# A change to a kernel

A Trainium2 kernel in Tile. Each change is traced through the code before it is run; then its result is given, and at the end why.

## The inputs

From the reference program:

~~~python
kernel_name = 'mk_gnn_preln_d1_gnn_r8_98e71b'
_drawn_inputs = setup_inputs
def setup_inputs(seed: int=0):
    np.random.seed(seed)
    _w = jnp.asarray
    def _rec_inputs():
        import jax
        import jax.numpy as jnp
        _gk = jax.random.key(seed)
        x = -0.0005121 + 1.001 * jax.random.normal(jax.random.fold_in(_gk, 1), (12500, 64), jnp.float32)
        _s = jax.random.randint(jax.random.fold_in(_gk, 2), (100000,), 0, 12500, jnp.int32)
        _d = jax.random.randint(jax.random.fold_in(_gk, 3), (100000,), 0, 12500, jnp.int32)
        _loop = jnp.arange(12500, dtype=jnp.int32)
        src = jnp.concatenate([_s, _d, _loop])
        dst = jnp.concatenate([_d, _s, _loop])
        _o = jnp.argsort(dst, stable=True)
        src = src[_o]
        dst = dst[_o]
        edge_weight1 = jax.random.uniform(jax.random.fold_in(_gk, 12), (212500, 1), jnp.float32, 0.0, 0.999999)
        return (x, src, dst, edge_weight1)
    x, src, dst, edge_weight1 = _rec_inputs()
    def _L0_gnn_setup():
        import jax, jax.numpy as jnp
        import numpy as np
        N_NODES = 6250
        N_EDGES = 100000
        NODE_NF = 64
        HIDDEN_NF = 128
        def _linear_params(key, fan_in, fan_out):
            kw, kb = jax.random.split(key)
            bound = 1.0 / np.sqrt(fan_in)
            W = jax.random.uniform(kw, (fan_in, fan_out), minval=-bound, maxval=bound, dtype=jnp.float32)
            b = jax.random.uniform(kb, (fan_out,), minval=-bound, maxval=bound, dtype=jnp.float32)
            return (W, b)
        key = jax.random.key(seed)
        ks = jax.random.split(key, 8)
        h = jax.random.normal(ks[0], (N_NODES, NODE_NF), dtype=jnp.float32)
        row = jax.random.randint(ks[1], (N_EDGES,), 0, N_NODES)
        col = jax.random.randint(ks[2], (N_EDGES,), 0, N_NODES)
        dist = jax.random.uniform(ks[3], (N_EDGES, 1), dtype=jnp.float32)
        eW1, eb1 = _linear_params(ks[4], 2 * NODE_NF + 1, HIDDEN_NF)
        eW2, eb2 = _linear_params(ks[5], HIDDEN_NF, HIDDEN_NF)
        nW1, nb1 = _linear_params(ks[6], HIDDEN_NF + NODE_NF, HIDDEN_NF)
        nW2, nb2 = _linear_params(ks[7], HIDDEN_NF, NODE_NF)
        return {'h': h, 'row': row, 'col': col, 'dist': dist, 'eW1': eW1, 'eb1': eb1, 'eW2': eW2, 'eb2': eb2, 'nW1': nW1, 'nb1': nb1, 'nW2': nW2, 'nb2': nb2}
    _L0_gnn_all = _L0_gnn_setup()
    _L0_gnn_in = {k: v for k, v in _L0_gnn_all.items() if k in ('eW1', 'eb1', 'eW2', 'eb2', 'nW1', 'nb1', 'nW2', 'nb2')}
    del _L0_gnn_all
    return {'x': x, 'src': src, 'dst': dst, 'edge_weight1': edge_weight1, 'L0_gnn_eW1': _L0_gnn_in['eW1'], 'L0_gnn_eb1': _L0_gnn_in['eb1'], 'L0_gnn_eW2': _L0_gnn_in['eW2'], 'L0_gnn_eb2': _L0_gnn_in['eb2'], 'L0_gnn_nW1': _L0_gnn_in['nW1'], 'L0_gnn_nb1': _L0_gnn_in['nb1'], 'L0_gnn_nW2': _L0_gnn_in['nW2'], 'L0_gnn_nb2': _L0_gnn_in['nb2']}
def setup_inputs(seed=0):
    import zlib
    import numpy as np
    out = dict(_drawn_inputs(seed))
    spreads = {}
    factors = {'edge_weight1': 43.543, 'L0_gnn_eb1': 2.706, 'L0_gnn_nb1': 4.602}
    for name, (base, spread) in spreads.items():
        noise = np.random.default_rng([zlib.crc32(name.encode()), seed]).standard_normal(out[name].shape)
        drawn = base * np.exp(spread * noise) if base else spread * noise
        out[name] = jnp.asarray(drawn.astype(out[name].dtype))
    for name, factor in factors.items():
        out[name] = (out[name] * factor).astype(out[name].dtype)
    return out
~~~

## The kernel

This version passes the check below. Parts that the changes do not touch are left out, as marked.

~~~python
import itertools
from contextlib import ExitStack
import concourse.bass as bass
import concourse.tile as tile
from concourse import mybir
from concourse._compat import with_exitstack
from concourse.masks import make_identity
F32 = mybir.dt.float32
F16 = mybir.dt.float16
BF16 = mybir.dt.bfloat16
I32 = mybir.dt.int32
AF = mybir.ActivationFunctionType
OP = mybir.AluOpType
AX = mybir.AxisListType
PSUM = bass.MemoryType.PSUM
DRAM = bass.MemoryType.DRAM
P = 128
L = 125
WL = 30
STEP = 15
SPAN = 7 * STEP + WL
FRONT = 16
FEW = 12
NQR = 4
BLK = 1024
QR = BLK // NQR
TB = BLK // P
PAIR = 2 * BLK
BEYOND = 20
G = 4
W = 144
EPS = 1e-5
LEVELS = [(1, 18, 0), (1, 32, 0), (2, 58, 32), (2, 79, 96), (2, 101, 96), (2, 123, 96), (2, 145, 96), (2, 165, 128)]
LEVELS += [(1, 184, 0), (1, 194, 32), (1, 202, 96), (1, 208, 128)]
ENDS = [P * sum(n for n, _, _ in LEVELS[: w + 1]) for w in range(len(LEVELS))]
SURE = [end - spare for end, (_, _, spare) in zip(ENDS, LEVELS)]
ROWS = ENDS[-1]
CAP = ROWS // P
FIRST = 4
ZP, ZB = 96, 5
FILL0, FILL_EACH, FILL_LATE = 22, 2, 8
AFTER = mybir.DependencyInfo(mybir.DependencyClass.Sync, mybir.DependencyReason.DATA)
def rows_of(ap, parts):
    return bass.AP(tensor=ap.tensor, offset=ap.offset, ap=[[0, parts], [1, ap.shape[-1]]])
@with_exitstack
def tile_gnn(ctx: ExitStack, tc: tile.TileContext, x, src, dst, ew, eW1, eb1, eW2, eb2, nW1, nb1, nW2, nb2, out):
    nc = tc.nc
    N, D = x.shape
    H = eW2.shape[0]
    E = src.shape[0]
    assert D == 64 and H == P and N % L == 0
    NB = N // L
    assert NB % G == 0 and NB <= P
    NP = -(-E // PAIR)
    LAST = E - (NP - 1) * PAIR
    PAD = PAIR - LAST
    assert LEVELS[-1][1] == -(-E // BLK) and PAD < BLK and PAD % FEW == 0 and (-PAD) % QR >= FEW
    const = ctx.enter_context(tc.tile_pool(name="const", bufs=1))
    dram = ctx.enter_context(tc.tile_pool(name="dram", bufs=1, space=DRAM))
    q = dram.tile([(NB * CAP + 1) * P, W], F32, name="q")
    zeros = const.tile([ZP, P * G * W // ZP], F32, name="zeros")
# ... lines 62 to 71 left out
    def fill(w, B, r):
        part = quads[B : B + ZB, r * G * W : min(r + P, ENDS[w]) * G * W].rearrange("b (r n) -> r b n", r=ZP)
        i = nc.scalar.dma_start(part, zeros[:, None, : part.shape[-1]].to_broadcast(list(part.shape))).ins
        for group in ("rows", "loads"):
            tc.declare_no_dep(i, group=group, reason="rows of ranks that lie before the empty slots")
        tc.add_to_no_dep_group(f"fills{w}", i)
        filled[w].append(i.name)
    def rows16(dma, to, of):
        for part in (slice(0, 112), slice(112, L)):
            dma(to[part], of[part])
    CH = 12
    NE, EARLY = 16, 30
    x_rows = x.rearrange("(l b) d -> l b d", b=NB)
    ident = const.tile([P, P], F32, name="ident")
    make_identity(nc, ident)
    identb = const.tile([P, P], BF16, name="identb")
    nc.vector.tensor_copy(identb, ident)
    part_i = const.tile([P, 1], I32, name="part_i")
    nc.gpsimd.iota(part_i, pattern=[[0, 1]], base=0, channel_multiplier=1)
    part = const.tile([P, 1], F32, name="part")
    nc.vector.tensor_copy(part, part_i)
    part1 = const.tile([P, 1], F32, name="part1")
    nc.vector.tensor_scalar(part1, part, 1.0, None, op0=OP.add)
    nodes_i = const.tile([P, L], I32, name="nodes_i")
    nc.gpsimd.iota(nodes_i, pattern=[[1, L]], base=1, channel_multiplier=0)
    ahead_i = const.tile([P, P], I32, name="ahead_i")
    nc.gpsimd.iota(ahead_i, pattern=[[1, P]], base=0, channel_multiplier=-1)
    early_i = const.tile([P, TB, TB], I32, name="early_i")
    nc.gpsimd.iota(early_i, pattern=[[1, TB], [-1, TB]], base=0, channel_multiplier=0)
    nodes1 = const.tile([P, L], F32, name="nodes1")
    nc.vector.tensor_copy(nodes1, nodes_i)
    w1 = const.tile([P, 2, H], F32, name="w1")
    w1n = const.tile([P, H], F32, name="w1n")
# ... lines 105 to 108 left out
    eb1b = const.tile([P, H], F32, name="eb1b")
    nc.gpsimd.dma_start(eb1b, rows_of(eb1, P))
    w1d = const.tile([P, H], F32, name="w1d")
    nc.gpsimd.dma_start(w1d, rows_of(eW1[2 * D : 2 * D + 1, :], P))
    w2 = const.tile([P, H], F32, name="w2")
    nc.gpsimd.dma_start(w2, eW2)
    w1g = const.tile([P, H], F32, name="w1g")
    nc.gpsimd.dma_start(w1g, nW1[D:, :])
    w2n = const.tile([P, D], F32, name="w2n")
    nc.gpsimd.dma_start(w2n, nW2)
    nb1c = const.tile([P, 1], F32, name="nb1c")
    nc.gpsimd.dma_start(nb1c, bass.AP(tensor=nb1.tensor, offset=nb1.offset, ap=[[1, P], [1, 1]]))
    b2r = const.tile([1, G, H], F32, name="b2r")
    nc.gpsimd.dma_start(b2r, bass.AP(tensor=eb2.tensor, offset=eb2.offset, ap=[[0, 1], [0, G], [1, H]]))
    eb2r = b2r[:, 0, :]
    nb2b = const.tile([P, D], F32, name="nb2b")
    nc.gpsimd.dma_start(nb2b, rows_of(nb2, P))
    same = const.tile([P, 1], F32, name="same")
    plus = const.tile([P, 1], F32, name="plus")
    nc.vector.tensor_scalar(plus, part, -15.5, 1.0 / 32, op0=OP.add, op1=OP.mult)
    nc.vector.tensor_scalar(plus, plus, float(3 * 2**22), None, op0=OP.add)
    nc.vector.tensor_scalar(plus, plus, -float(3 * 2**22), None, op0=OP.add)
    nc.vector.scalar_tensor_tensor(same, plus, -32.0, part, op0=OP.mult, op1=OP.add)
    nc.vector.tensor_scalar(plus, same, float(WL + 1), None, op0=OP.is_equal)
    nc.vector.scalar_tensor_tensor(same, plus, -1e6, same, op0=OP.mult, op1=OP.add)
    ones = const.tile([1, P], F32, name="ones")
    nc.vector.memset(ones, 1.0)
    before = const.tile([P, P], BF16, name="before")
    nc.vector.tensor_scalar(before, ahead_i, 0.0, float(G), op0=OP.is_gt, op1=OP.mult)
    rest = const.tile([P, P], BF16, name="rest")
    nc.vector.tensor_scalar(rest, ahead_i, 0.5, float(G), op0=OP.is_lt, op1=OP.mult)
    early = const.tile([P, TB, TB], F32, name="early")
    nc.vector.tensor_scalar(early, early_i, 0.0, float(G), op0=OP.is_gt, op1=OP.mult)
    bad = const.tile([P, 2], F32, name="bad")
    nc.vector.memset(bad, 0.0)
    ta = dram.tile([P * NB, H], F32, name="ta")
    tb = dram.tile([P * NB, H], F32, name="tb")
    dests = dram.tile([NP, NQR, 2, QR], BF16, name="dests")
    tb0 = dram.tile([FRONT + P * NE, H], F32, name="tb0")
    ta_buckets, tb_buckets = (t.rearrange("(l b) f -> l b f", b=NB) for t in (ta, tb))
    def product(s, hr, ps, tag, to):
        abs_ = []
        for a in range(2):
            half = slice(a * D, (a + 1) * D)
            ab = ps.tile([P, G // 2, H], F32, name="ab", tag=tag)
            for i in range(G // 2):
                nc.tensor.matmul(ab[:, i], hr[half, i, :], w1[half, s, :], start=True, stop=True)
            abs_.append(ab)
        for a in range(2):
            nc.scalar.copy(to.rearrange("l (i a) h -> l a i h", a=2)[:, a], abs_[a])
    hd = dram.tile([P, NB // 2, P], F32, name="hd")
    bkE = const.tile([P, 2 * TB, NP], F32, name="bkE")
    locE = const.tile([P, 2 * TB, NP], F32, name="locE")
    offE = const.tile([P, 2 * TB, NP], F32, name="offE")
    base_i = const.tile([1, NP], I32, name="base_i")
    NW = 3
    wins = [const.tile([P, 2, 2, H], F32, name=f"win{i}") for i in range(NW)]
    for win in wins:
        nc.vector.memset(win, 0.0)
    def extra_rows(dma):
        dma(tb0[:FRONT], zeros[:FRONT, :H])
        for win in wins:
            for i, row in enumerate((eW1[2 * D : 2 * D + 1, :], eb1)):
                of = bass.AP(tensor=row.tensor, offset=row.offset, ap=[[0, 2], [0, 2], [1, H]])
                for a in range(2):
                    dma(win[a * 32 + WL + i :: 64, :, a, :], of)
    out_rows = out.rearrange("(l b) d -> l b d", b=NB)
    def nodes_in(B, sb):
        b = B * G
        xr = sb.tile([L, G, D], F32, name="xr")
        rows16(nc.sync.dma_start, xr, x_rows[:, b : b + G, :])
        nc.gpsimd.tensor_tensor(xr, xr, nb2b[:L, None, :].to_broadcast([L, G, D]), op=OP.add)
        hr = sb.tile([P, G // 2, P], F32, name="hrn")
        nc.sync.dma_start(hr, hd[:, b // 2 : b // 2 + G // 2, :])
        return xr, hr
    def nodes(B, xr, hr, ps, sb, tag):
        b = B * G
        zs = sb.tile([P, 2, G // 2, L], F32, name="zs")
        z = [ps.tile([P, G // 2, L], F32, name="z", tag=tag) for _ in range(2)]
        for a in range(2):
            nc.tensor.matmul(z[a], w1g, aggT[:, b + a : b + G : 2, :], start=True, stop=False)
        for a in range(2):
            half = slice(a * D, (a + 1) * D)
            nc.tensor.matmul(z[a], w1n[half, :], hr[half, :, :L], start=False, stop=True)
        for a in range(2):
            nc.scalar.activation(zs[:, a], z[a], AF.Silu, bias=nb1c)
        yield
        o = ps.tile([L, G, D], F32, name="o", tag=tag)
        for t in range(G):
            nc.tensor.matmul(o[:, t, :], zs[:, t % 2, t // 2, :], w2n, start=True, stop=True)
        yield
        os_ = sb.tile([L, G, D], F32, name="os")
# ... lines 201 to 203 left out
    NQ = 4
    ld = ctx.enter_context(tc.tile_pool(name="ld", bufs=2))
    wk = ctx.enter_context(tc.tile_pool(name="wk", bufs=2))
    cnt = ctx.enter_context(tc.tile_pool(name="cnt", bufs=1))
    qsp = ctx.enter_context(tc.tile_pool(name="qs", bufs=8))
    top = ctx.enter_context(tc.tile_pool(name="to", bufs=4))
    with ExitStack() as work:
        mm = work.enter_context(tc.tile_pool(name="mm", bufs=4, space=PSUM))
        p2p = work.enter_context(tc.tile_pool(name="p2", bufs=2, space=PSUM))
        sgp = work.enter_context(tc.tile_pool(name="sg", bufs=1, space=PSUM))
        work.enter_context(
            tc.manual_schedule(
                engines={mybir.EngineType.PE, mybir.EngineType.DVE, mybir.EngineType.Activation, mybir.EngineType.SP}
            )
        )
        full = sgp.tile([P, NB], F32, name="full")
        nc.tensor.matmul(full, before, identb[:, :NB], start=True, stop=True)
        nc.vector.memset(full, -1.0)
        mine = cnt.tile([P, TB, NB], F32, name="mine")
        sums = []
        blk, lists = {}, {}
        nblocks = -(-E // BLK)
        needed = [min(w for w, (_, end, _) in enumerate(LEVELS) if s < end) for s in range(nblocks)]
        def load_rows(s):
            if s < nblocks:
                p, g = s // 2, s % 2
                if g == 0:
                    bc = ld.tile([P, 2, QR], BF16, name="bc")
                    lists[p] = [bc, None]
                bc, _ = lists[p]
                if g == 0 or p == 0:
                    m = 1 if p == 0 else 2
                    r = dests[p, 0, g]
                    of = bass.AP(tensor=r.tensor, offset=r.offset, ap=[[2 * QR, NQR], [0, 32], [1, m * QR]])
                    nc.sync.dma_start(bc[:, g : g + m].rearrange("p g e -> p (g e)"), of)
                blk[s] = [bc[:, g]]
        def windows(p):
            table, front, end = (tb, FRONT, NB * P) if 2 * p >= EARLY else (tb0, 0, NE * P)
            if p == 0:
                table, end = tb0[: FRONT + G * P], G * P
            assert 2 * p < EARLY or len(done_b) == NB // G
            at = nc.sync.value_load(base_i[:, p : p + 1], min_val=front, max_val=FRONT + end - SPAN)
            for a in range(NQR):
                rows = table[bass.ds(at - front, SPAN), :]
                of = [[H, WL], [NQR * STEP * H, 2], [1, H]]
                of = bass.AP(tensor=rows.tensor, offset=rows.offset + a * STEP * H, ap=of)
                nc.sync.dma_start(wins[p % NW][a * 32 : a * 32 + WL, :, a % 2, :], of)
        def load(s):
            if s < nblocks:
                p, g = s // 2, s % 2
                if g == 0:
                    if p != 1:
                        windows(p)
                    lists[p][1] = ld.tile([P, 2, QR], F32, name="pick")
                blk[s] += [wins[p % NW][:, g], lists[p][1][:, g]]
            if s:
                load_rows(s + 1)
        def weights(s):
            if s < nblocks:
                p, g = s // 2, s % 2
                pick = lists[p][1][:, g]
                e0 = s * BLK
                m = 1 if p == 0 or e0 + 2 * BLK > E else 2
                if m == 2 or e0 + BLK <= E:
                    of = bass.AP(tensor=ew.tensor, offset=ew.offset + e0, ap=[[QR, NQR], [BLK, m], [1, QR]])
                    nc.sync.dma_start(lists[p][1][WL::32, g : g + m, :], of)
                else:
                    for a in range(NQR):
                        m = min(QR, E - e0 - a * QR)
                        if m > 0:
                            of = bass.AP(tensor=ew.tensor, offset=ew.offset + e0 + a * QR, ap=[[m, 1], [1, m]])
                            nc.sync.dma_start(pick[a * 32 + WL : a * 32 + WL + 1, :m], of)
        def count(s):
            if s > 0:
                nc.tensor.matmul(full, rest, sums.pop(), start=False, stop=True, skip_group_check=True)
            if s < nblocks:
                bc, win, pick = blk[s]
                p, g = s // 2, s % 2
                whole = p > 0 and (2 * p + 2) * BLK <= E
                buckets = bkE[:, g * TB : (g + 1) * TB, p]
                oh = wk.tile([P, TB, NB], BF16, name="oh")
                nc.vector.tensor_tensor(
                    oh,
                    nodes1[:, None, :NB].to_broadcast([P, TB, NB]),
                    buckets[:, :, None].to_broadcast([P, TB, NB]),
                    op=OP.is_equal,
                )
                each = wk.tile([P, NB], BF16, name="each")
                with nc.allow_low_precision("whole numbers up to eight"):
                    nc.vector.tensor_reduce(each, oh.rearrange("p t b -> p b t"), AX.X, OP.add)
                sums.append(each)
            limits = [(SURE[w], OP.is_gt) for w in ready_at if s == ready_at[w]]
            closed = s > 0 and (s == nblocks or needed[s] != needed[s - 1])
            if closed:
                limits.append((SURE[needed[s - 1]], OP.is_lt))
            if s == nblocks:
                limits.append((ROWS, OP.is_gt))
            if limits:
                u = wk.tile([P, NB], F32, name="u")
                v = wk.tile([P, 1], F32, name="v")
            for limit, op in limits:
                nc.vector.tensor_scalar(u, full, float(G * limit - 1), None, op0=op)
                nc.vector.tensor_reduce(v, u, AX.X, OP.max)
                nc.vector.tensor_tensor(bad[:, 1:2], bad[:, 1:2], v, op=OP.add)
            if s == nblocks:
                return
            if closed and LEVELS[needed[s - 1]][2]:
                nc.vector.tensor_scalar(full, full, float(G * ENDS[needed[s - 1]] - 1), None, op0=OP.max)
            if not whole:
                nc.vector.tensor_scalar(pick, bc, same, plus, op0=OP.is_equal, op1=OP.add)
            elif g == 0:
                nc.vector.tensor_scalar(lists[p][1], lists[p][0], same, plus, op0=OP.is_equal, op1=OP.add)
            yield
            if g == 0 or not whole:
                weights(s)
            nc.tensor.matmul(full, before, each, start=False, stop=True, skip_group_check=True)
            if g == 0:
                assert p in scaled
                both = bkE[:, :, p].rearrange("p (g t) -> p g t", g=2)
                wide = [P, 2, TB, TB]
                eq = wk.tile(wide, F32, name="eq")
                nc.vector.tensor_tensor(
                    eq, both[:, :, :, None].to_broadcast(wide), both[:, :, None, :].to_broadcast(wide), op=OP.is_equal
                )
                nc.vector.tensor_tensor(eq, eq, early[:, None].to_broadcast(wide), op=OP.mult)
                pre = wk.tile([P, 2 * TB], F32, name="pre")
                nc.vector.tensor_reduce(pre.rearrange("p (g t) -> p g t", g=2), eq, AX.X, OP.add)
                nc.vector.tensor_tensor(offE[:, :, p], offE[:, :, p], pre, op=OP.add)
            yield
            nc.vector.tensor_tensor(mine, oh, full[:, None, :].to_broadcast([P, TB, NB]), op=OP.mult)
            rank = wk.tile([P, TB], F32, name="rank")
            nc.vector.tensor_reduce(rank, mine, AX.X, OP.add)
            to = top.tile([P, TB], I32, name="to")
            nc.vector.scalar_tensor_tensor(
                to, rank, float(G * ROWS - 1), offE[:, g * TB : (g + 1) * TB, p], op0=OP.min, op1=OP.add
            )
            blk[s].append(to)
            yield
        def send(s):
            p, g = s // 2, s % 2
            assert p in scaled
            _, win, pick, to = blk.pop(s)
            n = min(BLK, E - s * BLK)
            nt = -(-n // P)
            yield
            halves = [[sum(4 * i + 2 * a + t < nt for a in range(2)) for t in range(2)] for i in range(2)]
            qps = [mm.tile([P, 2, 2, H], F32, name="qp", tag="mm") for _ in range(2)]
            for t in range(2):
                for i, n_of in enumerate(halves):
                    if n_of[t]:
                        at = slice(64 * i, 64 * i + 64)
                        nc.tensor.matmul(
                            qps[i][:, t, : n_of[t]], pick[at, t * P : (t + 1) * P], win[at, : n_of[t]], start=True, stop=True
                        )
            parts = []
            for i, qp in enumerate(qps):
                qs = qsp.tile([P, 2, 2, W], F32, name="qs")
                same = [(slice(0, 2), 2)] if halves[i] == [2, 2] else [
                    (slice(t, t + 1), k) for t, k in enumerate(halves[i]) if k
                ]
                for ts, k in same:
                    nc.scalar.copy(qs[:, ts, :k, :H], qp[:, ts, :k, :])
                parts.append((i, same, qs))
            for i, same, qs in parts:
                places = locE[:, g * TB : (g + 1) * TB, p].rearrange("p (i a t) -> p i t a", a=2, i=2)
                for ts, k in same:
                    at = places[:, i, ts, :k]
                    nc.scalar.copy(qs[:, ts, :k, H:], at[:, :, :, None].to_broadcast(list(at.shape) + [W - H]))
                for a in range(2):
                    for t in range(2):
# ... lines 374 to 376 left out
                        k = min(P, n - j * P)
                        ins = nc.gpsimd.indirect_dma_start(
                            out=q[:],
                            out_offset=bass.IndirectOffsetOnAxis(ap=to[:k, j : j + 1], axis=0),
                            in_=qs[:k, t, a, :],
                            in_offset=None,
                        ).ins
                        tc.declare_no_dep(ins, group="rows", reason="each edge has a row of its own")
                        tc.declare_no_dep(ins, group="loads", reason="loaded ranks were full before")
                        for w in filled:
                            if s < ready_at[w]:
                                tc.declare_no_dep(ins, group=f"fills{w}", reason="ranks before the empty slots")
                            for zeroed in filled[w] if s >= ready_at[w] else []:
                                tc.add_manual_dep(ins, zeroed, AFTER)
                        tc.add_to_no_dep_group("rows", ins)
                        tc.add_to_no_dep_group(f"rows{needed[s]}", ins)
                        last_rows[s] = ins
                yield
        last_rows = {}
        def send_all(s0, s1):
            for s in range(s0, s1):
                load(s + 2)
                i, rest = divmod(s - FILL0, FILL_EACH)
                if rest == 0 and 0 <= i < len(fills):
                    fill(*fills[i])
                for j, _ in enumerate(itertools.zip_longest(count(s + 1), send(s))):
                    pending[needed[s]] -= j == PIECES - 1
                    yield
        batches = [(w, B, n) for w, (n, _, _) in enumerate(LEVELS) for B in range(NB // G)]
        steps = [(w, B, n, g) for w, B, n in batches for g in range(n)]
        PIECES = 1 + TB // G
        pending = [needed.count(w) for w in range(len(LEVELS))]
        batch, st = {}, {}
        most = max(n for _, _, n in batches)
        def fetch(i):
            if i >= len(batches):
# ... lines 413 to 415 left out
            while B not in done_a:
                next(feed)
            at = B * G * ROWS + G * (ENDS[c] - n * P)
            qt = ld2.tile([P, G * most, W], F32, name="qt")
            ins = nc.sync.dma_start(
                qt[:, : G * n, :].rearrange("p j w -> p (j w)"),
                q[at : at + G * n * P, :].rearrange("(p j) w -> p (j w)", p=P),
            ).ins
            for later in range(c + 1, len(LEVELS)):
                tc.declare_no_dep(ins, group=f"rows{later}", reason="these ranks were full before")
            tc.add_manual_dep(ins, last_rows[LEVELS[c][1] - 1].name, AFTER)
            tc.add_to_no_dep_group("loads", ins)
            a = ld2.tile([P, G, H], F32, name="a")
            nc.sync.dma_start(a, ta_buckets[:, B * G : B * G + G])
            batch[c, B] = [qt, a, None]
            if c == len(LEVELS) - 1:
                node_in[B] = nodes_in(B, ndp[0])
        def of(k):
            c, B, n, g = steps[k]
            return batch[c, B], [((g * G + t) % n * G + (g * G + t) // n, (g * G + t) // n) for t in range(G)]
        def s_lr(k):
            (qt, _, _), tiles = of(k)
            loc = qt.rearrange("p j w -> p (j w)").bitcast(BF16)
            lr = mm.tile([P, G, P], F32, name="lr", tag="mm")
            for t, (j, _) in enumerate(tiles):
                at = 2 * (j * W + H) + 1
                nc.tensor.matmul(lr[:L, t, :], loc[:, at : at + 1].to_broadcast([P, L]), identb, start=True, stop=True)
            st[k] = {"lr": lr}
        def s_one_t(k):
            oneT = wk.tile([L, G, P], F32, name="oneT")
            nc.vector.tensor_scalar(oneT, st[k].pop("lr")[:L], part1[:L, :], None, op0=OP.is_equal)
            st[k]["oneT"] = oneT
        def s_pt(k):
            (qt, a, _), tiles = of(k)
            oneT = st[k].pop("oneT")
            pt = mm.tile([P, G, P], F32, name="pt", tag="mm")
            for t, (j, _) in enumerate(tiles):
                nc.tensor.matmul(
                    pt[:, t, :], qt[:, j, :H], ident, is_transpose=True, start=t == 0, stop=False, skip_group_check=True
                )
            for b, same in itertools.groupby(range(G), lambda t: tiles[t][1]):
                same = list(same)
                cols = slice(same[0], same[-1] + 1)
                nc.tensor.matmul(
                    pt[:, cols, :], a[:L, b, :], oneT[:, cols, :], start=False, stop=True, skip_group_check=True
                )
            e1 = wk.tile([P, G, P], F32, name="e1")
            nc.scalar.activation(e1, pt, AF.Silu)
            st[k]["e1"] = e1
        def s_one(k):
            (qt, _, _), tiles = of(k)
            c, B, n, g = steps[k]
            wide = [P, G // n, n, L]
            loc = qt[:, : G * n, H : H + 1].rearrange("p (j b) w -> p b j w", b=G)
            one = wk.tile([P, G, L], F32, name="one")
            nc.vector.tensor_tensor(
                one.rearrange("p (b j) l -> p b j l", j=n),
                nodes1[:, None, None, :].to_broadcast(wide),
                loc[:, tiles[0][1] : tiles[0][1] + G // n].to_broadcast(wide),
                op=OP.is_equal,
            )
            st[k]["one"] = one
            if g == n - 1:
                fetch(c * (NB // G) + B + NQ)
        def s_bias(k):
            p2 = p2p.tile([P, G, H], F32, name="p2")
            nc.scalar.copy(p2, b2f)
            st[k]["p2"] = p2
        def s_p2(k):
            e1, p2 = st[k].pop("e1"), st[k].pop("p2")
            for t in range(G):
                nc.tensor.matmul(
                    p2[:, t, :], e1[:, t, :], w2, start=False, stop=t == G - 1, skip_group_check=True
                )
            e2 = wk.tile([P, G, H], F32, name="e2")
            nc.scalar.activation(e2, p2, AF.Silu)
            st[k]["e2"] = e2
        def s_seg(k):
            c, B, n, g = steps[k]
            item, tiles = of(k)
            if g == 0:
                item[2] = sgp.tile([P, G, L], F32, name="seg")
            e2, one = st[k].pop("e2"), st[k].pop("one")
            for t, (j, b) in enumerate(tiles):
                nc.tensor.matmul(item[2][:, b, :], e2[:, t, :], one[:, t, :], start=j < G, stop=j >= G * (n - 1))
        def s_add(k):
            c, B, n, g = steps[k]
            if g < n - 1:
                return
            v = aggT[:, B * G : B * G + G, :]
            seg = batch.pop((c, B))[2]
            if c == 0:
                nc.vector.tensor_copy(v, seg)
            else:
                nc.vector.tensor_tensor(v, v, seg, op=OP.add)
            if c == len(LEVELS) - 1:
                tails.append(nodes(B, *node_in.pop(B), mm, ndp[1], "mm"))
# ... lines 513 to 517 left out
        def norm(xs, n, early=False):
            xs = xs[:, :n, :]
            wide = [P, n, D]
            mean = fp.tile([P, NE], F32, name="mean")[:, :n]
            nc.vector.tensor_reduce(mean, xs, AX.X, OP.add)
            nc.vector.tensor_scalar(mean, mean, 1.0 / D, None, op0=OP.mult)
            cen = fp1.tile([P, NE, D], F32, name="cen")[:, :n]
            nc.vector.tensor_tensor(cen, xs, mean[:, :, None].to_broadcast(wide), op=OP.subtract)
            if early:
                nc.vector.tensor_tensor(xs, cen, cen, op=OP.mult)
            else:
                nc.scalar.activation(xs, cen, AF.Square)
            yield
            var = fp.tile([P, NE], F32, name="var")[:, :n]
            nc.vector.tensor_reduce(var, xs, AX.X, OP.add)
            nc.vector.tensor_scalar(var, var, 1.0 / D, EPS, op0=OP.mult, op1=OP.add)
            nc.scalar.activation(var, var, AF.Sqrt)
            yield
            nc.vector.reciprocal(var, var)
            nc.vector.scalar_tensor_tensor(xs, cen, 0.0, var[:, :, None].to_broadcast(wide), op0=OP.max, op1=OP.mult)
            yield
        def turned(xs, g):
            ht = mm.tile([P, G // 2, P], F32, name="ht", tag="mm")
            for i in range(G // 2):
                nc.tensor.transpose(
                    ht[:, i, :], xs[:, g + 2 * i : g + 2 * i + 2, :].rearrange("p j d -> p (j d)"), ident
                )
            hr = fp.tile([P, G // 2, P], F32, name="hr")
            nc.scalar.copy(hr, ht)
            return hr
        def first_rows(g):
            hr = turned(x0, g)
            yield
            got = fp.tile([P, G, H], F32, name="got")
            product(1, hr, mm, "mm", got)
            yield
            nc.scalar.dma_start(tb0[FRONT:].rearrange("(j p) f -> p j f", p=P)[:, g : g + G, :], got)
            yield
        def loaded(b0, n, xs):
            for part_ in (slice(0, 112), slice(112, L)):
                nc.sync.dma_start(xs[part_, :n, :], x_rows[part_, b0 : b0 + n, :])
            yield
        def normed(b0, n, xs):
            yield from norm(xs, n)
            yield
            ready.add(b0)
        def products(b0, g, xs):
# ... lines 565 to 568 left out
            rows_a = fp.tile([P, G, H], F32, name="rows_a")
# ... lines 570 to 574 left out
            got = fp.tile([P, G, H], F32, name="got")
# ... lines 576 to 580 left out
        def turns(todo, width):
            todo, doing = [x if type(x) is tuple else (None, x) for x in todo], []
            while todo or doing:
                if todo and len(doing) < width and (todo[0][0] is None or todo[0][0] in ready):
                    doing.append(todo.pop(0)[1])
                for d in list(doing):
                    if next(d, 0) == 0:
                        doing.remove(d)
                    else:
                        yield
        def destinations():
            far = lp.tile([NP, 1], F32, name="far")
            nc.vector.tensor_scalar(far, part[:NP], NP - 1.5, float(BEYOND), op0=OP.is_gt, op1=OP.mult)
            lim = lp.tile([NP, 1], F32, name="lim")
            nc.vector.tensor_scalar(lim, part[:NP], EARLY / 2 - 0.5, float((NB - NE) * P), op0=OP.is_gt, op1=OP.mult)
            nc.vector.tensor_scalar(lim, lim, float(NE * P - SPAN), None, op0=OP.add)
            low = lp.tile([NP, 1], F32, name="low")
            nc.vector.tensor_scalar(low, part[:NP], EARLY / 2 - 0.5, -float(FRONT), op0=OP.is_lt, op1=OP.mult)
            few = lp.tile([NP, 1], F32, name="few")
# ... lines 600 to 605 left out
            base = lp.tile([NP, 1], F32, name="base")
# ... lines 607 to 620 left out
            lot = mm.tile([1, NP], F32, name="lot", tag="mm")
# ... lines 622 to 624 left out
        def by_edges():
            for k0 in range(0, 2 * TB, 4):
                tr = mm.tile([P, 4, NP], F32, name="tr", tag="mm")
                for k in range(4):
                    nc.tensor.transpose(tr[:, k, :], sf[:, (k0 + k) * P : (k0 + k + 1) * P], ident[:NP, :NP])
                nc.scalar.add(srcE[:, k0 : k0 + 4, :], tr, float(NB + 1))
                yield
        def sources(p0, p1):
# ... lines 633 to 640 left out
            if p1 == NP:
                end = (nblocks - 1) % 2 * TB
                nt, k = divmod(E - (nblocks - 1) * BLK, P)
                over = lp.tile([P, 1], F32, name="over")
                nc.vector.tensor_scalar(over, part, k - 0.5, 1000.0, op0=OP.is_gt, op1=OP.mult)
                last_ = bkE[:, end + nt, NP - 1 : NP]
                nc.vector.tensor_tensor(last_, last_, over, op=OP.add)
                nc.vector.memset(bkE[:, end + nt + 1 : 2 * TB, NP - 1], 1000.0)
                yield
        def scale(p0, p1):
            v = bkE[:, :, p0:p1]
            q4 = lp.tile([P, 2 * TB, p1 - p0], F32, name="q4", tag=f"q4{p0}")
            nc.vector.tensor_scalar(q4, v, 0.5 - G / 2 - 1.0, 1.0 / G, op0=OP.add, op1=OP.mult)
            nc.vector.tensor_scalar(q4, q4, float(3 * 2**22), None, op0=OP.add)
            yield
            nc.vector.tensor_scalar(q4, q4, -float(3 * 2**22), None, op0=OP.add)
            nc.vector.scalar_tensor_tensor(offE[:, :, p0:p1], q4, float(ROWS * G - G), v, op0=OP.mult, op1=OP.add)
            scaled.update(range(p0, p1))
        def checks():
            ends = lp.tile([NP, 2, 2 * NQR], F32, name="ends")
            for i, (op, sign, limit) in enumerate(((OP.max, 1.0, WL - 0.5), (OP.min, -1.0, 0.5))):
                nc.vector.tensor_reduce(ends[:, i, :], fv, AX.X, op)
                nc.vector.tensor_tensor(ends[:, i, :], ends[:, i, :], lo, op=OP.subtract)
                nc.vector.tensor_scalar(ends[:, i, :], ends[:, i, :], sign, limit, op0=OP.mult, op1=OP.is_gt)
                yield
            nc.vector.tensor_reduce(bad[:NP, 0:1], ends.rearrange("p i g -> p (i g)"), AX.X, OP.max)
            yield
        def groups():
            starts = list(range(0, NB, CH))
            size = lambda b0: min(CH, NB - b0)
            of = [(b0, size(b0), xss[i % len(xss)]) for i, b0 in enumerate(starts)]
            todo = [loaded(*of[0]), loaded(*of[1]), normed(*of[0])]
            for i, b0 in enumerate(starts):
                if i + 2 < len(starts):
                    todo.append((b0, loaded(*of[i + 2])))
                todo += [(b0, products(b0, g, of[i][2])) for g in range(0, size(b0), G)]
                if i + 1 < len(starts):
                    todo.insert(len(todo) - size(b0) // G + 1, normed(*of[i + 1]))
            return todo
        done_a, done_b, ready, scaled = [], [], set(), set()
        feeding = ExitStack()
        fp = feeding.enter_context(tc.tile_pool(name="fp", bufs=3, side="right"))
        fp1 = feeding.enter_context(tc.tile_pool(name="fp1", bufs=1, side="right"))
        xss = [fp1.tile([P, CH, D], F32, name=f"xs{i}") for i in range(3)]
        for xs in xss:
            nc.gpsimd.memset(xs, 0.0)
        with tc.tile_pool(name="lists", bufs=1, side="right") as lp:
            x0 = lp.tile([P, NE, D], F32, name="x0")
            x0_rows = x[: NE * P, :].rearrange("(j p) d -> p j d", p=P)
            nc.sync.dma_start(x0[:, :G, :], x0_rows[:, :G, :])
            root = lp.tile([1, 1], F32, name="root")
            nc.scalar.activation(root, ones[:, :1], AF.Sqrt)
            srcR = lp.tile([NP, PAIR], I32, name="srcR")
            dstR = lp.tile([NP, PAIR], I32, name="dstR")
            f, sf = (lp.tile([NP, PAIR], F32, name=n) for n in ("f", "sf"))
            srcE = lp.tile([P, 2 * TB, NP], F32, name="srcE")
            fv = f.rearrange("p (g e) -> p g e", e=QR)
            lo = lp.tile([NP, 2 * NQR], F32, name="lo")
            steps15 = lp.tile([P, 2 * NQR], F32, name="steps15")
            nc.vector.tensor_scalar(steps15, nodes1[:, : 2 * NQR], 1.0, float(STEP), op0=OP.subtract, op1=OP.mult)
            rowsD = lp.tile([NP, NQR, 2, QR], BF16, name="rowsD")
            nc.vector.memset(srcR[96:NP, LAST:], N)
            vec = lambda v, lo_, n, m: bass.AP(tensor=v.tensor, offset=v.offset + lo_, ap=[[m, n], [1, m]])
            for to, v, queue in ((dstR, dst, nc.scalar), (srcR, src, nc.sync)):
                for p0, p1 in ((0, 96), (96, NP - 1)):
                    queue.dma_start(to[p0:p1, :], vec(v, p0 * PAIR, p1 - p0, PAIR))
                queue.dma_start(to[NP - 1 : NP, :LAST], vec(v, (NP - 1) * PAIR, 1, LAST))
            last = bass.AP(tensor=dst.tensor, offset=dst.offset + E - FEW, ap=[[PAD, 1], [0, PAD // FEW], [1, FEW]])
            nc.scalar.dma_start(dstR[NP - 1 : NP, LAST:].rearrange("p (r e) -> p r e", e=FEW), last)
            nc.sync.dma_start(x0[:, G:, :], x0_rows[:, G:, :])
            extra_rows(nc.sync.dma_start)
            near, far = norm(x0[:, :G, :], G, True), norm(x0[:, G:, :], NE - G)
            places, table = destinations(), first_rows(0)
            next(near)
# ... lines 715 to 734 left out
            for _ in range(2):
                list(todo.pop(0))
            sending = send_all(0, 2 * FIRST)
            feed = itertools.chain(far, *(first_rows(g) for g in range(G, NE, G)))
# ... lines 739 to 748 left out
        aggp = ctx.enter_context(tc.tile_pool(name="aggp", bufs=1))
        aggT = aggp.tile([P, NB, L], F32, name="aggT")
        b2f = aggp.tile([P, G, H], F32, name="b2f")
        for _ in range(2):
            p2 = p2p.tile([P, G, H], F32, name="p2")
            nc.tensor.matmul(p2, ones, b2r, start=True, stop=True)
            nc.scalar.copy(b2f, p2)
        ld2 = work.enter_context(tc.tile_pool(name="ld2", bufs=NQ))
        ndp = []
        pieces = send_all(2 * FIRST, nblocks)
        LEAD = 3 * PIECES
# ... lines 760 to 773 left out
        at = 0
        for k in range(first, len(steps) + 2):
            for s in turn:
                if s is None:
# ... lines 778 to 786 left out
                    for _ in range(2):
                        if not ndp and next(feed, 0) == 0:
                            feeding.close()
                            for name, bufs in (("nd_in", NQ + 2), ("nd", 2)):
                                ndp.append(work.enter_context(tc.tile_pool(name=name, bufs=bufs, side="right")))
# ... lines 792 to 800 left out
    flag_i = const.tile([1, 1], I32, name="flag_i")
    with tc.tile_pool(name="fl", bufs=1) as fl, tc.tile_pool(name="flp", bufs=1, space=PSUM) as flp:
        fp = flp.tile([1, P], F32, name="fp")
        s = fl.tile([P, 1], F32, name="s")
        nc.vector.tensor_tensor(s, bad[:, 0:1], bad[:, 1:2], op=OP.add)
        nc.tensor.transpose(fp, s, ident)
        m = fl.tile([1, 1], F32, name="m")
# ... lines 808 to 810 left out
    with tc.If(flag > 0):
        general_sums(tc, N, E, NB, H, src, dst, ew, ta, tb, aggT, w1d, eb1b, w2, ident, ones, eb2r, part)
        with tc.tile_pool(name="fin", bufs=2) as fin, tc.tile_pool(name="fps", bufs=4, space=PSUM) as fps:
# ... lines 814 to 816 left out
def general_sums(tc, N, E, NB, H, src, dst, ew, ta, tb, aggT, w1d, eb1b, w2, ident, ones, eb2r, part):
    nc = tc.nc
    NR = -(-(N + P) // P)
    ET = E // P
    with ExitStack() as ctx:
        gd = ctx.enter_context(tc.tile_pool(name="gd", bufs=1, space=DRAM))
        gc = ctx.enter_context(tc.tile_pool(name="gc", bufs=1))
        gw = ctx.enter_context(tc.tile_pool(name="gw", bufs=1))
        gp = ctx.enter_context(tc.tile_pool(name="gp", bufs=1, space=PSUM))
        sums = gd.tile([NR * P, H], F32, name="sums")
        zero = gc.tile([P, H], F32, name="zero")
# ... lines 828 to 831 left out
        diff = gc.tile([P, P], I32, name="diff")
        nc.gpsimd.iota(diff, pattern=[[1, P]], base=0, channel_multiplier=-1)
        before = gc.tile([P, P], F32, name="before")
        nc.vector.tensor_scalar(before, diff, 0.0, None, op0=OP.is_lt)
        spare = gc.tile([P, 1], F32, name="spare")
        nc.vector.tensor_scalar(spare, part, float(N), None, op0=OP.add)
        def tile_of(at, n):
            col = lambda v: v[bass.ds(at, n)].rearrange("(p o) -> p o", o=1)
            si = gw.tile([P, 1], I32, name="si")
            nc.sync.dma_start(si[:n], col(src))
            di = gw.tile([P, 1], I32, name="di")
            nc.sync.dma_start(di[:n], col(dst))
            w = gw.tile([P, 1], F32, name="w")
            nc.sync.dma_start(w[:n], ew[bass.ds(at, n), :])
            pre = gw.tile([P, H], F32, name="gpre")
            nc.vector.tensor_scalar(pre[:n], w1d[:n], w[:n], None, op0=OP.mult)
            nc.vector.tensor_tensor(pre[:n], pre[:n], eb1b[:n], op=OP.add)
            for k, (idx, table) in enumerate(((si, ta[:]), (di, tb[:]))):
                got = gw.tile([P, H], F32, name=f"got{k}")
# ... lines 851 to 857 left out
            sf = gw.tile([P, 1], F32, name="gsf")
            nc.vector.tensor_copy(sf[:n], si[:n])
            srow = gp.tile([P, P], F32, name="srow")
            nc.tensor.transpose(srow[:n, :n], sf[:n].to_broadcast([n, n]), ident[:n, :n])
            same = gw.tile([P, P], F32, name="same")
            nc.vector.tensor_tensor(same[:n, :n], srow[:n, :n], sf[:n].to_broadcast([n, n]), op=OP.is_equal)
            scr = gw.tile([P, P], F32, name="scr")
            nc.vector.tensor_tensor(scr[:n, :n], same[:n, :n], before[:n, :n], op=OP.mult)
            off = gw.tile([P, 1], F32, name="off")
            nc.vector.tensor_reduce(off[:n], scr[:n, :n], AX.X, OP.max)
            to = gw.tile([P, 1], F32, name="gto")
            nc.vector.tensor_tensor(to[:n], spare[:n], sf[:n], op=OP.subtract)
            nc.vector.tensor_tensor(to[:n], to[:n], off[:n], op=OP.mult)
            ti = gw.tile([P, 1], I32, name="gti")
            nc.vector.tensor_tensor(ti[:n], to[:n], sf[:n], op=OP.add)
            pt = gp.tile([P, P], F32, name="gpt")
            nc.tensor.transpose(pt[:, :n], pre[:n], ident[:n, :n])
            e1 = gw.tile([P, P], F32, name="ge1")
            nc.scalar.activation(e1[:, :n], pt[:, :n], AF.Silu)
            p2 = gp.tile([P, H], F32, name="gp2")
            nc.tensor.matmul(p2[:n], ones[:, :n], eb2r, start=True, stop=False)
            nc.tensor.matmul(p2[:n], e1[:, :n], w2, start=False, stop=True)
            e2 = gw.tile([P, H], F32, name="ge2")
            nc.scalar.activation(e2[:n], p2[:n], AF.Silu)
            ps = gp.tile([P, H], F32, name="gps")
            nc.tensor.matmul(ps[:n], same[:n, :n], e2[:n], start=True, stop=True)
            add = gw.tile([P, H], F32, name="gadd")
# ... lines 885 to 896 left out
        for b in range(NB):
            sb = gw.tile([L, H], F32, name="sb")
            nc.sync.dma_start(sb, sums[: NB * L, :].rearrange("(l b) d -> l b d", b=NB)[:, b, :])
            tp = gp.tile([P, L], F32, name="tp")
            nc.tensor.transpose(tp, sb, ident[:L, :L])
            nc.scalar.copy(aggT[:, b, :], tp)
_INS = [
# ... lines 904 to 906 left out
_OUTS = [((12500, 64), "float32")]
def kernel(**inputs):
# ... lines 909 to 915 left out
    for name in _INS:
        a = _np.ascontiguousarray(inputs[name])
        arrays[f"in_{name}_dram"] = a
        args.append(nc.dram_tensor(f"in_{name}_dram", a.shape, _mybir.dt.from_np(a.dtype), kind="ExternalInput").ap())
    for i, (shape, dtype) in enumerate(_OUTS):
        dt = _mybir.dt.from_np(_np.dtype(dtype))
        args.append(nc.dram_tensor(f"out_{i}_dram", shape, dt, kind="ExternalOutput").ap())
# ... lines 923 to 927 left out
~~~

## The check

Each version is built for the chip and then run in the instruction-level simulator with its race detector on. The run must end, and the outputs must be finite and agree with the reference within bounds. A version can fail by a data race, a semaphore race, a deadlock, NaN or inf, wrong values, a read of memory that it has not written, or a refusal by the build. The simulator fills memory that was never written with NaN and refuses most reads of bytes that still belong to an earlier tile. Tile gives a tile its slot at its first write; tiles of one tag take their slots in the order in which the code first writes them, while other ready work may be reordered; a deadlock over slots is found when the kernel is built.

## Change 1, to the kernel above

~~~diff
--- before.py
+++ after.py
@@ -135,8 +135,8 @@
     nc.vector.memset(ones, 1.0)
     before = const.tile([P, P], BF16, name="before")
     nc.vector.tensor_scalar(before, ahead_i, 0.0, float(G), op0=OP.is_gt, op1=OP.mult)
-    rest = const.tile([P, P], BF16, name="rest")
-    nc.vector.tensor_scalar(rest, ahead_i, 0.5, float(G), op0=OP.is_lt, op1=OP.mult)
+    every = const.tile([P, P], BF16, name="every")
+    nc.vector.memset(every, float(G))
     early = const.tile([P, TB, TB], F32, name="early")
     nc.vector.tensor_scalar(early, early_i, 0.0, float(G), op0=OP.is_gt, op1=OP.mult)
     bad = const.tile([P, 2], F32, name="bad")
@@ -210,17 +210,16 @@
     with ExitStack() as work:
         mm = work.enter_context(tc.tile_pool(name="mm", bufs=4, space=PSUM))
         p2p = work.enter_context(tc.tile_pool(name="p2", bufs=2, space=PSUM))
-        sgp = work.enter_context(tc.tile_pool(name="sg", bufs=1, space=PSUM))
+        sgp = work.enter_context(tc.tile_pool(name="sg", bufs=2, space=PSUM))
         work.enter_context(
             tc.manual_schedule(
                 engines={mybir.EngineType.PE, mybir.EngineType.DVE, mybir.EngineType.Activation, mybir.EngineType.SP}
             )
         )
-        full = sgp.tile([P, NB], F32, name="full")
-        nc.tensor.matmul(full, before, identb[:, :NB], start=True, stop=True)
-        nc.vector.memset(full, -1.0)
+        base = cnt.tile([P, NB], F32, name="base")
+        nc.vector.memset(base, -1.0)
+        full = cnt.tile([P, NB], F32, name="full")
         mine = cnt.tile([P, TB, NB], F32, name="mine")
-        sums = []
         blk, lists = {}, {}
         nblocks = -(-E // BLK)
         needed = [min(w for w, (_, end, _) in enumerate(LEVELS) if s < end) for s in range(nblocks)]
@@ -274,8 +273,6 @@
                             of = bass.AP(tensor=ew.tensor, offset=ew.offset + e0 + a * QR, ap=[[m, 1], [1, m]])
                             nc.sync.dma_start(pick[a * 32 + WL : a * 32 + WL + 1, :m], of)
         def count(s):
-            if s > 0:
-                nc.tensor.matmul(full, rest, sums.pop(), start=False, stop=True, skip_group_check=True)
             if s < nblocks:
                 bc, win, pick = blk[s]
                 p, g = s // 2, s % 2
@@ -291,7 +288,6 @@
                 each = wk.tile([P, NB], BF16, name="each")
                 with nc.allow_low_precision("whole numbers up to eight"):
                     nc.vector.tensor_reduce(each, oh.rearrange("p t b -> p b t"), AX.X, OP.add)
-                sums.append(each)
             limits = [(SURE[w], OP.is_gt) for w in ready_at if s == ready_at[w]]
             closed = s > 0 and (s == nblocks or needed[s] != needed[s - 1])
             if closed:
@@ -302,13 +298,13 @@
                 u = wk.tile([P, NB], F32, name="u")
                 v = wk.tile([P, 1], F32, name="v")
             for limit, op in limits:
-                nc.vector.tensor_scalar(u, full, float(G * limit - 1), None, op0=op)
+                nc.vector.tensor_scalar(u, base, float(G * limit - 1), None, op0=op)
                 nc.vector.tensor_reduce(v, u, AX.X, OP.max)
                 nc.vector.tensor_tensor(bad[:, 1:2], bad[:, 1:2], v, op=OP.add)
             if s == nblocks:
                 return
             if closed and LEVELS[needed[s - 1]][2]:
-                nc.vector.tensor_scalar(full, full, float(G * ENDS[needed[s - 1]] - 1), None, op0=OP.max)
+                nc.vector.tensor_scalar(base, base, float(G * ENDS[needed[s - 1]] - 1), None, op0=OP.max)
             if not whole:
                 nc.vector.tensor_scalar(pick, bc, same, plus, op0=OP.is_equal, op1=OP.add)
             elif g == 0:
@@ -316,7 +312,9 @@
             yield
             if g == 0 or not whole:
                 weights(s)
-            nc.tensor.matmul(full, before, each, start=False, stop=True, skip_group_check=True)
+            here = mm.tile([P, 2, NB], F32, name="here", tag="mm")
+            nc.tensor.matmul(here[:, 0], before, each, start=True, stop=True)
+            nc.tensor.matmul(here[:, 1], every, each, start=True, stop=True)
             if g == 0:
                 assert p in scaled
                 both = bkE[:, :, p].rearrange("p (g t) -> p g t", g=2)
@@ -330,6 +328,8 @@
                 nc.vector.tensor_reduce(pre.rearrange("p (g t) -> p g t", g=2), eq, AX.X, OP.add)
                 nc.vector.tensor_tensor(offE[:, :, p], offE[:, :, p], pre, op=OP.add)
             yield
+            nc.vector.tensor_tensor(full, base, here[:, 0], op=OP.add)
+            nc.vector.tensor_tensor(base, base, here[:, 1], op=OP.add)
             nc.vector.tensor_tensor(mine, oh, full[:, None, :].to_broadcast([P, TB, NB]), op=OP.mult)
             rank = wk.tile([P, TB], F32, name="rank")
             nc.vector.tensor_reduce(rank, mine, AX.X, OP.add)
@@ -688,8 +688,6 @@
             x0 = lp.tile([P, NE, D], F32, name="x0")
             x0_rows = x[: NE * P, :].rearrange("(j p) d -> p j d", p=P)
             nc.sync.dma_start(x0[:, :G, :], x0_rows[:, :G, :])
-            root = lp.tile([1, 1], F32, name="root")
-            nc.scalar.activation(root, ones[:, :1], AF.Sqrt)
             srcR = lp.tile([NP, PAIR], I32, name="srcR")
             dstR = lp.tile([NP, PAIR], I32, name="dstR")
             f, sf = (lp.tile([NP, PAIR], F32, name=n) for n in ("f", "sf"))
@@ -707,6 +705,8 @@
                 queue.dma_start(to[NP - 1 : NP, :LAST], vec(v, (NP - 1) * PAIR, 1, LAST))
             last = bass.AP(tensor=dst.tensor, offset=dst.offset + E - FEW, ap=[[PAD, 1], [0, PAD // FEW], [1, FEW]])
             nc.scalar.dma_start(dstR[NP - 1 : NP, LAST:].rearrange("p (r e) -> p r e", e=FEW), last)
+            root = lp.tile([1, 1], F32, name="root")
+            nc.scalar.activation(root, ones[:, :1], AF.Sqrt)
             nc.sync.dma_start(x0[:, G:, :], x0_rows[:, G:, :])
             extra_rows(nc.sync.dma_start)
             near, far = norm(x0[:, :G, :], G, True), norm(x0[:, G:, :], NE - G)
~~~

### Trace

1. The diff, hunk by hunk.
 - Constants: `rest` (BF16 [128,128]) gives way to `every`, same shape, all 4.0.
 - PSUM: pool `sg` goes from `bufs=1` to 2. `full` leaves PSUM for SBUF pool `cnt`, and `base` [128,100] F32 joins it. The initial PE matmul and `sums` go.
 - `count`, start: the deferred `rest` matmul and `sums.append` go.
 - `count`, limits and clamp: these read and write `base`.
 - `count`, second part: `here` [128,2,100] F32 under tag "mm", with two matmuls.
 - `count`, third part: two DVE adds form `full` and the new `base`.
 - Lists section: `root` and its `Sqrt` move behind the scalar-queue DMA starts.

2. Does the PSUM still fit? Before: `mm` has 4 slots, `p2` has 2, and `sg` has tags `full` and `seg` at one each, so 8 banks. After: `sg` holds only `seg`, two slots of 4·125·4 = 2000 bytes, one bank each; 4+2+2 = 8. `here` is 2·100·4 = 800 bytes and fits a 2 KiB "mm" slot. SBUF growth is 800 bytes per partition, small; the total cannot be formed.

3. Does the new arithmetic give the same ranks? `ahead_i[k,m] = m-k`. `before` is 4 where m>k, and the old `rest` was 4 where m-k<0.5, that is m≤k. Their sum is 4 everywhere, which is `every`.
 - Trip s=0: `base` is -1; `here[:,0]` is 4 times the bucket's count in earlier partitions; `full = base + here[:,0]` equals the old PSUM value after its `before` matmul. Then `base` becomes -1 + 4·(block count) in all partitions.
 - Trip s=1: the old code added `rest` to reach that same total before the limits; the new code already holds it.
 - A middle trip, s=18: the limits compare against 4·SURE-1, and level 0 has spare 0, so no clamp. At s=32, the end of level 1 with spare 32, the maximum is taken on `base` before block 32's counts are added, as the old clamp was on `full`.
 - Last, s=208: only the limits run, then `return`. `base` already contains block 207, since its third part ran in `count(207)`.
 All values are integers below about 4·2304, exact in F32.

4. Could `full` be overwritten after `base` moved? The line `nc.vector.tensor_tensor(full, base, here[:, 0], op=OP.add)` stands before the update of `base`, so `full` takes the old base. A swap would be a wrong value; here the order is right. `mine`, the only later reader of `full`, follows. All are VectorE instructions on tracked tiles, and Tile supplies the same-engine waits that the Trainium skill (VectorE: DVE Perf Modes) says a read-after-write needs.

5. Do the two matmuls in one bank spoil each other? Both have `start=True`. By the Trainium skill (PSUM — Partial Sum Buffer), the second start clears `has_written` bits across the bank and leaves data alone. `here[:,0]` is one completed matmul with no later accumulation, so its data stays. The columns are 0–99 and 100–199. Both halves are written before DVE reads them.

6. Are the operands legal? Each of the two adds takes one SBUF tensor and one PSUM tensor, within VectorE's limit of one PSUM input. `mine` now takes two SBUF inputs, both starting at partition 0. `every` holds 4.0, exact in BF16. The in-place `base` updates are elementwise with equal patterns. `tensor_scalar(u, base, ...)` is F32 in SBUF.

7. Names: who else uses `rest`, `base`, `full`, `sums`? `send_all` binds its own `rest` by `divmod`; `destinations` binds its own local `base` from pool `lp`; `general_sums` has its own `sums`. `base_i` is a separate name. `count` closes over the outer `base`, assigned before any printed call.

8. Can the "mm" slots lock up? `here` is first written in the second part of `count(s+1)` and last read in the third, across a yield. In between, `send(s)` writes two `qp` tiles, each copied by ScalarE in the same part. So `here` plus two `qp` makes 3 of 4. A live `lr` between `s_lr` and `s_one_t` makes 4. `pt` is consumed by its `Silu` inside `s_pt`, so `lr`, `pt` and `here` make 3. In the early phase `product` holds two `ab` tiles and consumes them itself: 3 with `here`; `ht` and `tr` also close inside their own functions.
 
 Would a fifth exist? It needs two `lr` tiles open while a send part runs. The order of `turn` and its loop body are left out, so the number of open `lr` tiles cannot be counted; no printed line shows two.

9. Do `z` and `o` add to this? `o` also lives across a yield. But `nodes` is appended only when `c == len(LEVELS) - 1`, whose load depends on `last_rows[207]`, the last block's scatter. `count(207)` ran beside `send(206)`, so every `here` was read before a `z` or `o` opens.

10. Which order went with the removed matmuls? The old `full` alternated PE and DVE in one bank. Now `each` (two slots) is read by both matmuls in the same trip, and its next writer is two trips later; Tile tracks the release. `full` has one buffer, but writer and reader are both VectorE on a tracked tile, and Tile supplies the same-engine waits. `oh` is still read in the third part, unchanged.

11. Does a second `seg` slot break an accumulation? Each `item[2]` is its own tile, with starts given by `j < G`. For n=2, g=0 the tiles go (0,0),(4,0),(1,1),(5,1): each bucket's group closes before the next start clears the bank's bits. A second bank only loosens the wait on the DVE add.

12. Does moving `root` matter? `ones` was memset far earlier, and `root` has no printed reader. It is an activation placed after DMA issues on the same engine; no earlier printed line of the section needs it. The unprinted lines 715–734 come after it in either version.

13. Weighing: ranks, limits and clamp come out identical by hand, the banks come to exactly 8, and all operands are legal. The riskiest new access is `here` in the shared "mm" tag, held across a yield; the printed lives reach 4 of 4 slots, closed by the `tensor_tensor` reads in the next part of `count`. What remains is a possible slot deadlock if the unseen `turn` keeps two `lr` tiles open. The forecast is a pass.

Verdict before the run: it passes the check (chance of passing: 80 in 100).

### Result

The version passed the check. It also gave the right result on a Trainium2 chip.

## Why change 1 passed

A near version failed with a data race:

~~~text
PsumBankConflict: PSUM bank conflict (core 0): PE WRITE(counts_168) and the earlier DVE READ(counts_168) both use PSUM bank 7, partitions 0-31, and nothing orders them: the earlier instruction is DVE instruction #314 and engine PE is only synchronized with DVE instructions through #312.
[cut]
~~~

From that version to this one (the hunks that bear on the fault; 2 others are left out):

~~~diff
--- before.py
+++ after.py
@@ -209,8 +209,7 @@
     top = ctx.enter_context(tc.tile_pool(name="to", bufs=4))
     with ExitStack() as work:
-        mm = work.enter_context(tc.tile_pool(name="mm", bufs=3, space=PSUM))
+        mm = work.enter_context(tc.tile_pool(name="mm", bufs=4, space=PSUM))
         p2p = work.enter_context(tc.tile_pool(name="p2", bufs=2, space=PSUM))
         sgp = work.enter_context(tc.tile_pool(name="sg", bufs=2, space=PSUM))
-        ctp = work.enter_context(tc.tile_pool(name="ct", bufs=1, space=PSUM))
         work.enter_context(
             tc.manual_schedule(
@@ -218,16 +217,8 @@
             )
         )
-        counts = ctp.tile([P, P + G * P // 2], F32, name="counts")
-        full, places16 = counts[:, :NB], counts[:, P:].bitcast(BF16)
-        def apart(made, own, other):
-            here, there = ("PE", "DVE") if made.ins.engine == mybir.EngineType.PE else ("DVE", "PE")
-            tc.declare_no_dep(made.ins, group=other + there, reason="other columns of the bank")
-            tc.add_to_no_dep_group(own + here, made.ins)
-        of_counts = lambda made: apart(made, "counted", "placed")
-        of_places = lambda made: apart(made, "placed", "counted")
-        of_counts(nc.tensor.matmul(full, before, identb[:, :NB], start=True, stop=True))
-        of_counts(nc.vector.memset(full, -1.0))
+        base = cnt.tile([P, NB], F32, name="base")
+        nc.vector.memset(base, -1.0)
+        full = cnt.tile([P, NB], F32, name="full")
         mine = cnt.tile([P, TB, NB], F32, name="mine")
-        sums = []
         blk, lists = {}, {}
         nblocks = -(-E // BLK)
@@ -283,6 +274,4 @@
                             nc.sync.dma_start(pick[a * 32 + WL : a * 32 + WL + 1, :m], of)
         def count(s):
-            if s > 0:
-                of_counts(nc.tensor.matmul(full, rest, sums.pop(), start=False, stop=True, skip_group_check=True))
             if s < nblocks:
                 bc, win, pick = blk[s]
@@ -311,5 +299,5 @@
                 v = wk.tile([P, 1], F32, name="v")
             for limit, op in limits:
-                of_counts(nc.vector.tensor_scalar(u, full, float(G * limit - 1), None, op0=op))
+                nc.vector.tensor_scalar(u, base, float(G * limit - 1), None, op0=op)
                 nc.vector.tensor_reduce(v, u, AX.X, OP.max)
                 nc.vector.tensor_tensor(bad[:, 1:2], bad[:, 1:2], v, op=OP.add)
@@ -317,5 +305,5 @@
                 return
             if closed and LEVELS[needed[s - 1]][2]:
-                of_counts(nc.vector.tensor_scalar(full, full, float(G * ENDS[needed[s - 1]] - 1), None, op0=OP.max))
+                nc.vector.tensor_scalar(base, base, float(G * ENDS[needed[s - 1]] - 1), None, op0=OP.max)
             if not whole:
                 nc.vector.tensor_scalar(pick, bc, same, plus, op0=OP.is_equal, op1=OP.add)
@@ -325,5 +313,7 @@
             if g == 0 or not whole:
                 weights(s)
-            of_counts(nc.tensor.matmul(full, before, each, start=False, stop=True, skip_group_check=True))
+            here = mm.tile([P, 2, NB], F32, name="here", tag="mm")
+            nc.tensor.matmul(here[:, 0], before, each, start=True, stop=True)
+            nc.tensor.matmul(here[:, 1], every, each, start=True, stop=True)
             if g == 0:
                 assert p in scaled
@@ -339,5 +329,7 @@
                 nc.vector.tensor_tensor(offE[:, :, p], offE[:, :, p], pre, op=OP.add)
             yield
-            of_counts(nc.vector.tensor_tensor(mine, oh, full[:, None, :].to_broadcast([P, TB, NB]), op=OP.mult))
+            nc.vector.tensor_tensor(full, base, here[:, 0], op=OP.add)
+            nc.vector.tensor_tensor(base, base, here[:, 1], op=OP.add)
+            nc.vector.tensor_tensor(mine, oh, full[:, None, :].to_broadcast([P, TB, NB]), op=OP.mult)
             rank = wk.tile([P, TB], F32, name="rank")
             nc.vector.tensor_reduce(rank, mine, AX.X, OP.add)
@@ -445,22 +437,12 @@
             (qt, _, _), tiles = of(k)
             loc = qt.rearrange("p j w -> p (j w)").bitcast(BF16)
-            lr = places16.rearrange("p (t e) -> p t e", t=G)
+            lr = mm.tile([P, G, P], F32, name="lr", tag="mm")
             for t, (j, _) in enumerate(tiles):
                 at = 2 * (j * W + H) + 1
-                of_places(
-                    nc.tensor.matmul(
-                        lr[:L, t, :],
-                        loc[:, at : at + 1].to_broadcast([P, L]),
-                        identb,
-                        is_transpose=True,
-                        start=True,
-                        stop=True,
-                        skip_group_check=True,
-                    )
-                )
+                nc.tensor.matmul(lr[:L, t, :], loc[:, at : at + 1].to_broadcast([P, L]), identb, start=True, stop=True)
             st[k] = {"lr": lr}
         def s_one_t(k):
             oneT = wk.tile([L, G, P], F32, name="oneT")
-            of_places(nc.vector.tensor_scalar(oneT, st[k].pop("lr")[:L], part1[:L, :], None, op0=OP.is_equal))
+            nc.vector.tensor_scalar(oneT, st[k].pop("lr")[:L], part1[:L, :], None, op0=OP.is_equal)
             st[k]["oneT"] = oneT
         def s_pt(k):
~~~

The weakest place is the rank count, where TensorE writes PSUM that VectorE reads every block. It holds because `here` is a tile of its own under tag "mm". Its two matmuls and the readers `nc.vector.tensor_tensor(full, base, here[:, 0], op=OP.add)` and the `base` add are tracked with no exemption. The bank is refilled only after those reads. `full` and `base` are in SBUF.

The near version kept `full` and `places16` as columns of one tile, `counts`, and its `apart` helper used `declare_no_dep` with the reason "other columns of the bank". That removed the edges between count matmuls and the VectorE reads of `lr`, and between the transposes into `lr` and the VectorE accesses to `full`. The message reports this: PE WRITE and earlier DVE READ of `counts_168`, bank 7, partitions 0-31, PE synchronized only through #312 while the read is #314. It does not say which of the two directions.

The deciding rule is in the message and the Trainium skill's PSUM page: two engines are kept apart by bank and quadrant, and disjoint columns still collide. This version, run on a chip, gave the right result; the near version's chip behaviour is not shown.

Ranks also stay equal: `before` plus the old `rest` is 4 everywhere, which is `every`, and `full` is formed before `base` moves.

The trace in hindsight. The forecast was right. Steps 3, 5, 8 and 10 decided it: equal ranks, no accumulation broken by the second start, the life of `here`, and tracked releases. Recounts agree: 18 ranks of 128 rows give 2304; `here` is 800 bytes; 4+2+2 banks is 8; `here`, two `qp` and one `lr` fill four slots. One sentence of step 3 is false: in `LEVELS` the entry that ends at 32 is `(1, 32, 0)`, with spare 0, so no clamp runs at s=32. The first clamp is at s=58, where `(2, 58, 32)` closes. The conclusion stands, because there too the maximum is taken on `base` before block 58's counts are added. Step 8 rested on the left-out order of `turn`; the result settles that no slot deadlock arises. The trace weighed the shared-bank hazard only lightly, in steps 5 and 10, without stating that the `here` edges carry no exemption.

To carry over. When counts and another product are moved between PSUM tiles, check whether any exemption drops the edge between a TensorE write and a VectorE access in the same bank and quadrant; disjoint columns do not excuse it. When a running sum moves to SBUF, check that it is read before it is advanced.
